# A change to a kernel

A Trainium2 kernel in raw Bass. Each change is traced through the code before it is run; then its result is given, and at the end why.

## The inputs

From the reference program:

~~~python
kernel_name = 'mk_sandwich_d4_jaxref_r8_53e42c'
~~~

The reference program's inputs, by name, type and shape:

~~~text
L0_attn_x: float32 [2, 1024, 512]
L0_attn_Wq: float32 [512, 16, 32]
L0_attn_bq: float32 [16, 32]
L0_attn_Wk: float32 [512, 16, 1]
L0_attn_bk: float32 [16, 1]
L0_attn_Wv: float32 [512, 16, 1]
L0_attn_bv: float32 [16, 1]
L0_ffn_gate_w: float32 [1792, 512]
L0_ffn_gate_su: float32 [1792, 4]
L0_ffn_gate_sv: float32 [4, 512]
L0_ffn_up_w: float32 [1792, 512]
L0_ffn_up_su: float32 [1792, 4]
L0_ffn_up_sv: float32 [4, 512]
L0_ffn_down_w: float32 [512, 1792]
L0_ffn_down_su: float32 [512, 4]
L0_ffn_down_sv: float32 [4, 1792]
L1_attn_Wqkv: float32 [512, 544]
L1_attn_Wo: float32 [512, 512]
L1_ffn_sign: float32 [512, 512]
L1_ffn_scale: float32 []
L2_attn_in_proj_w: float32 [10304, 512]
L2_attn_conv_weight: float32 [6144, 4]
L2_attn_conv_bias: float32 [6144]
L2_attn_dt_bias: float32 [64]
L2_attn_A_log: float32 [64]
L2_attn_D: float32 [64]
L2_attn_norm_weight: float32 [4096]
L2_attn_out_proj_w: float32 [512, 4096]
L2_ffn_scaling0: float32 [512]
L2_ffn_scaling2: float32 [512]
L2_ffn_scaling4: float32 [512]
L2_ffn_bias: float32 [512]
L2_ffn_w1_bits: int32 [512, 512]
L2_ffn_w3_bits: int32 [512, 512]
L3_attn_Wqkv: float32 [512, 384]
L3_attn_bqkv: float32 [384]
L3_attn_Wo: float32 [128, 512]
L3_attn_bo: float32 [512]
L3_ffn_gate_qweight: int32 [64, 1376]
L3_ffn_gate_scales: float16 [4, 1376]
L3_ffn_gate_zeros: int32 [4, 172]
L3_ffn_up_qweight: int32 [64, 1376]
L3_ffn_up_scales: float16 [4, 1376]
L3_ffn_up_zeros: int32 [4, 172]
L3_ffn_down_qweight: int32 [172, 512]
L3_ffn_down_scales: float16 [11, 512]
L3_ffn_down_zeros: int32 [11, 64]
~~~

## The kernel

This version passes the check below. Parts that the changes do not touch are left out, as marked.

~~~python
from contextlib import ExitStack, contextmanager
import numpy as np
import concourse.bass as bass
from concourse import mybir
F32 = mybir.dt.float32
F16 = mybir.dt.float16
I32 = mybir.dt.int32
ALU = mybir.AluOpType
ACT = mybir.ActivationFunctionType
AXX = mybir.AxisListType.X
ds = bass.ds
P = 128
TOK = 2048
NT = TOK // P
NB = 2
TPB = NT // NB
# ... lines 17 to 20 left out
KT = C // P
# ... lines 22 to 26 left out
RANK = 4
# ... lines 28 to 49 left out
def loop(eng, n, *tallies):
    outside = [(t.base, t.off) for t, _ in tallies]
# ... lines 52 to 59 left out
def build(nc, A, start=0, stop=8):
    yb = 1 if start == 0 else 0
    ctx = ExitStack()
    with ctx:
# ... lines 64 to 78 left out
        arena = sb("arena", [P, 38100], F32)
        def carve(at, shape, dt):
            n = int(np.prod(shape))
            words = n if dt in (F32, I32) else n // 2
            v = arena[:, at // 4:at // 4 + words]
# ... lines 84 to 248 left out
        for c in range(4):
            for k in range(KT):
                for m, (h_, l_) in enumerate(((gh, gl), (uh, ul))):
# ... lines 252 to 268 left out
        def steps0():
            steps, made = [], 0
            def chunk(n=1):
                nonlocal made
                for _ in range(n):
# ... lines 274 to 308 left out
            for g in range(NG):
# ... lines 310 to 319 left out
                if g + 1 < NG:
                    add(after, 1, ("qkv", g + 1))
                    for q, part in enumerate(ATTN0[1:]):
# ... lines 323 to 335 left out
                chunk(len(chunks))
                steps += [("tile", g, j) for j in range(GT)]
            return steps
        STEPS0 = steps0()
        w1_rk = sem("w1_rk")
        w1_raw = [sem(f"w1_raw{q}") for q in range(RAW1)]
        w1_fac = sem("w1_fac")
        w1_made = sem("w1_made")
        w1_ps = sem("w1_ps")
        w_eff = sem("w_eff")
        w_hi = sem("w_hi")
        w_lo = sem("w_lo")
        gate_ready = sem("gate_ready")
        up_ready = sem("up_ready")
        silu_ok = sem("silu_ok")
        hid_ok = sem("hid_ok")
        hid_hi = sem("hid_hi")
        hid_lo = sem("hid_lo")
        H2, D2 = 32, 16
        QR = 3 * D2
        HALF = 64
        a2_qs = carve(0, [H2 // 2, TPB * P], F16)
        a2_p = carve(65536, [8, 4 * P], F32)
        a2_wh = carve(122880, [KT, 544], F16)
        a2_wl = carve(127232, [KT, 544], F16)
        a2_oh = carve(90624, [KT, C], F16)
        a2_ol = carve(94720, [KT, C], F16)
        a2_qh = carve(98816, [KT, GW], F16)
        a2_ql = carve(102912, [KT, GW], F16)
        a2_ks = [carve(107008, [TPB * P], F16), carve(133664, [TPB * P], F16)]
        a2_kh = carve(109056, [TPB * P], F16)
        a2_kl = carve(111104, [TPB * P], F16)
        VW = 32
        a2_v = [carve(119072, [TPB, VW], F32), carve(135712, [TPB, VW], F32)]
        a2_mx = carve(90112, [2, 2, H2], F32)
        a2_z = carve(120096, [P], F16)
        a2_p2 = carve(81920, [4, 4 * P], F32)
        a2_ps = [a2_p[:, 0:4], a2_p[:, 4:8], a2_p2]
        a2_ac = [carve(120352, [4 * P], F32), carve(131584, [4 * P], F32)]
        a2_ar = carve(113696, [H2, D2], F32)
        a2_ah = carve(115744, [KT, P], F16)
        a2_al = carve(116768, [KT, P], F16)
        a2_mt = carve(117920, [P], F16)
        a2_rd = carve(118176, [H2], F32)
        a2_cm = carve(32768, [2, 3, P], F16)
        a2_raw = carve(131584, [2, 544], F32)
        a2_rwo = carve(65536, [KT, C], F32)
        a2_in = sem("a2_in")
        a2_whi = sem("a2_whi")
        a2_wlo = sem("a2_wlo")
        a2_khi = sem("a2_khi")
        a2_qhi = sem("a2_qhi")
        a2_dma = sem("a2_dma")
        a2_ms = sem("a2_ms")
        a2_md = sem("a2_md")
        a2_mc = sem("a2_mc")
        a2_mrow = sem("a2_mrow")
        a2_s = sem("a2_s")
        a2_e = sem("a2_e")
        a2_pv = sem("a2_pv")
        a2_ev = sem("a2_ev")
        a2_at = sem("a2_at")
        a2_o = sem("a2_o")
        a2_tr = sem("a2_tr")
        a2_thi = sem("a2_thi")
        a2_tlo = sem("a2_tlo")
        WITHIN2 = (4, 6, 8, 10)
        LAST1 = 3
        KDMA, HDMA = 3 * 2, 3 * 8
        QDMA = KDMA + HDMA * 2
        def max_units(t):
            n = (t + 1) * P
            units = []
            for first, w in ((0, min(n, 512)), (512, n - 512)):
                if w > 0:
                    units += [(g * (H2 // 2) + h, 512 // w, first, w) for h in range(0, H2 // 2, 512 // w)
                              for g in range(2)]
            return units
        def masks2(half, part):
            v = a2_cm[half * HALF:(half + 1) * HALF, (half + part) % 2]
# ... lines 416 to 422 stand in the diff
                 ("x_scale", 19), ("x_norm", 20), ("x", 21), ("hi", 22), ("lo", 23))
        LEAD2 = 7
# ... lines 425 to 454 stand in the diff
            return ring, when
        RING2, WHEN2 = plan2()
        AT2 = {piece: r for r, piece in enumerate(RING2)}
        DONE2 = [max(r for r, piece in enumerate(RING2) if piece[:2] == ("max", p)) for p in range(NT)]
        def tails2():
            at, s = {}, 0
            for p in range(NT - 1):
                s = max(first2[p + 1], s + 23 if p else 0)
                for what, j in TAIL2:
                    at.setdefault(s + j, []).append((what, p))
            return at
        TAILS2 = tails2()
        def steps2():
            steps, r, rows, slot3 = [], 0, 0, -1
            for p, (b, t) in enumerate(SEQ2):
                for i in range(units2[p]):
                    now = first2[p] + i
                    if now > max(TAILS2) and slot3 < WITHIN3 and (now - max(TAILS2)) % 4 == 0:
                        steps.append(("ffn", slot3))
                        slot3 += 1
                    if p == 13 and i == 0:
                        steps.append(("ffn_weights", 0))
                    if p >= EARLY4 and i == 0:
                        steps.append(("piece", p - EARLY4))
# ... lines 479 to 485 stand in the diff
                        steps.append(("tile", p))
                    steps.append(("score", p, i))
                    if i % 4 == 2:
                        if i >= 4:
                            steps.append(("value", p, i // 4 - 1))
                            if i // 4 == t + 1:
                                steps.append(("evacuate", p, 0))
                        elif p:
                            steps.append(("value", p - 1, 2 * SEQ2[p - 1][1] + 1))
                            steps.append(("evacuate", p - 1, 1))
                    steps += TAILS2.get(now, [])
            p = NT - 1
            assert max(TAILS2) < first2[NT]
            steps += [("value", p, 2 * SEQ2[p][1] + 1), ("evacuate", p, 1)]
            ahead = [what for what, _ in TAIL2[:8]]
            for n in range(slot3, len(ENTRY3) + 4):
                steps.append(("ffn", n))
                if n in (LAST3 + 1, LAST3 + 2):
                    steps.append(("piece", NT - EARLY4 + n - LAST3 - 1))
                if n == LAST3 + 3:
                    steps.append(("dt_weights", 0))
                for _ in range(2 if n < LAST3 - 2 else len(ahead)):
                    if ahead:
                        steps.append((ahead.pop(0), p))
            return steps
        EARLY4 = NT - 6
        WITHIN3, LAST3 = 7, 12
        ENTRY3 = list(range(LAST3)) + [None] + list(range(LAST3, NT))
        FIRST3 = NT - 1
        def steps3(t):
            steps = []
            has = lambda e: 0 <= e < len(ENTRY3)
            if has(t - 3):
                steps.append(("hi", t - 3))
            steps.append(("stats", t))
            if has(t - 3):
                steps.append(("lo", t - 3))
            if has(t + 1) and ENTRY3[t + 1] is not None:
                steps.append(("y", t + 1))
            if has(t):
                steps += [("y_scale", t), ("y_norm", t)]
            if has(t - 2):
                steps += [("x_scale", t - 2), ("x_norm", t - 2)]
            if has(t):
                steps.append(("add", t))
            if has(t - 2):
                steps.append(("x_turn", t - 2))
            return steps
        def tile3(e):
            b, t = SEQ2[NT - 1 if ENTRY3[e] is None else ENTRY3[e]]
            return b * TPB + t
        def bank3(e):
            return ps_m if ENTRY3[e] is None else psum[:, e % 2, :]
        STEPS2 = steps2()
        slots2 = [st for st in STEPS2 if st[0] in ("score", "row")]
        SLOT2 = {st: e for e, st in enumerate(slots2)}
        group2 = [first2[p] // 4 for p in range(NT)]
        def paired2():
            left, unit, half = {}, {}, 1
            for what, p, *u in STEPS2:
                if what == "score":
                    half = u[0] % 2
                elif what == "ring" and RING2[p][0] == "max":
                    q, n = RING2[p][1:]
                    rest = left.setdefault(q, list(max_units(SEQ2[q][1])))
                    other = [m for m in rest if m[2] == rest[0][2] and m[0] // (H2 // 2) != half]
                    unit[q, n] = other[0] if other else rest[0]
                    rest.remove(unit[q, n])
                    half = unit[q, n][0] // (H2 // 2)
            return unit
        UNIT2 = paired2()
        s3_raw = carve(122880, [KT, C], F32)
        s3_h = carve(98816, [KT, C], F16)
        s3_l = carve(102912, [KT, C], F16)
        s3_s = carve(122400, [8], F32)
        s3_in = sem("s3_in")
        s3_scale = sem("s3_scale")
        s3_w = sem("s3_w")
        s3_sp = sem("s3_sp")
        s3_eps = sem("s3_eps")
        HS, PS, GS, KC = 64, 64, 8, 4
# ... lines 567 to 628 left out
        m4_wlo = sem("m4_wlo")
# ... lines 630 to 735 left out
        S6 = TPB * P
# ... lines 737 to 750 left out
        a6_ph = carve(57360, [TPB, P], F16)
        a6_pl = carve(59408, [TPB, P], F16)
# ... lines 753 to 788 left out
        def sp_l0_attn(sp):
# ... lines 790 to 792 left out
            row = lambda n, w: A[n].rearrange("a b -> (a b)").rearrange("(o n) -> o n", o=1).broadcast_to([P, w])
            sp.dma_start(b0q.rearrange("p d h -> p (d h)"), row("L0_attn_bq", C)).then_inc(a0_in, 16)
            sp.dma_start(b0[:, D0:2 * D0], row("L0_attn_bk", D0)).then_inc(a0_in, 16)
            sp.dma_start(b0[:, 2 * D0:], row("L0_attn_bv", D0)).then_inc(a0_in, 16)
        def sp_l0(sp):
            load_x(sp, 0)
            sp.wait_ge(w1_made, 2)
            for m, (wide, narrow) in enumerate((("gate_suT", "gate_sv"), ("up_suT", "up_sv"), ("down_sv", "down_suT"))):
                for part in range(3):
                    rows = slice(32 * part + RANK * m, 32 * part + RANK * (m + 1))
                    sp.dma_start(fac_w[rows, :], A[wide]).then_inc(w1_fac, 16)
                    sp.dma_start(fac_n[rows, m, :], A[narrow]).then_inc(w1_fac, 16)
            for i, (m, k, cols, _, _) in enumerate(chunks):
# ... lines 806 to 914 left out
        def rank(pe, i):
            m, k, cols, _, _ = chunks[i]
# ... lines 917 to 1053 left out
                elif what == "maxima":
                    dve.wait_ge(a0_ex, n + 1)
                    nc.vector.tensor_tensor(pv0, lg0, qkv0[:, :, 2 * D0:].unsqueeze(2).broadcast_to([P, GT, D0, D0]),
                                            ALU.mult)
                    ch.mark(nc.vector.tensor_reduce(sm0, lg0, AXX, ALU.add))
                elif what == "weights":
                    ch.wait(ch())
                    nc.vector.reciprocal(sm0, sm0)
                    ch.link(nc.vector.tensor_reduce(o0, pv0, AXX, ALU.add))
                    ch.link(nc.vector.tensor_tensor(o0, o0, sm0, ALU.mult))
                    ch.link(nc.vector.tensor_reduce(sc0[:, 0, :], o0, AXX, ALU.add))
                    ch.mark(nc.vector.tensor_scalar(sc0[:, 0, :], sc0[:, 0, :], 1.0 / D0, None, ALU.mult))
                elif what == "means":
                    ch.wait(ch())
                    ch.link(nc.vector.tensor_tensor(o0, o0, sc0[:, 0, :].unsqueeze(2).broadcast_to([P, GT, D0]),
                                                    ALU.subtract))
                    ch.link(nc.vector.tensor_tensor(sq0, o0, o0, ALU.mult))
                    ch.link(nc.vector.tensor_reduce(sc0[:, 3, :], sq0, AXX, ALU.add))
                    nc.vector.tensor_scalar(sc0[:, 1, :], sc0[:, 3, :], 1.0 / D0, float(EPS), ALU.mult,
                                            ALU.add).then_inc(a0_var, 1)
                elif what == "add":
                    dve.wait_ge(a0_var, 2 * n + 2)
                    ch.link(nc.vector.tensor_tensor(o0, o0, sc0[:, 2, :].unsqueeze(2).broadcast_to([P, GT, D0]), ALU.mult))
                    for j in range(GT):
                        xv = x[:, n * GT + j, :].rearrange("p (d h) -> p d h", h=H0)
                        v = nc.vector.tensor_tensor(xv, xv, o0[:, j, :].unsqueeze(2).broadcast_to([P, D0, H0]), ALU.add)
                    v.then_inc(x_sd0, 1)
                elif what == "up":
                    g, f = n, f[0]
                    i = g * F0 + f
                    dve.wait_ge(up_ready, i + 1)
                    dve.wait_ge(silu_ok, i + 1)
                    if f >= 2:
                        dve.wait_ge(hid_lo, i - 1)
                    nc.vector.scalar_tensor_tensor(out=hd1[:, f % 2, :], in0=ps_g[:, 2 * (f % 2) + 1, :], scalar=ACTS / WS,
                                                   in1=sg1[:, f % 2, :], op0=ALU.mult, op1=ALU.mult).then_inc(hid_ok, 1)
                    if f:
                        dve_l0_low(dve, g, f - 1)
                    if g == 1 and f in WITHIN2:
                        k = WITHIN2.index(f)
                        dve.wait_ge(a2_whi, k + 1)
                        nc.vector.scalar_tensor_tensor(out=a2_wl[:, k, :], in0=a2_raw[:, k % 2, :], scalar=WS,
                                                       in1=a2_wh[:, k, :], op0=ALU.mult, op1=ALU.subtract).then_inc(a2_wlo, 1)
                elif what == "hidden":
                    dve_l0_low(dve, n, F0 - 1)
                elif what == "carry":
                    Tail.dve_lo(dve, entry0("tail", n * GT + GT - 1), n * GT + GT - 1)
                elif what == "tile":
                    j = f[0]
                    i = n * GT + j
                    e = entry0("tail", i)
                    Tail.dve_y_stats(dve, ch, i, j, y_psum(j))
                    Tail.dve_y_scale(dve, ch, i, j)
                    Tail.dve_add(dve, i, i, j)
                    Tail.dve_x(dve, ch, i, e, i, j)
                    if j:
                        Tail.dve_lo(dve, e - 1, i - 1)
        def dve_l0_low(dve, g, f):
            dve.wait_ge(hid_hi, g * F0 + f + 1)
            nc.vector.tensor_tensor(hid_l[:, f, :], hd1[:, f % 2, :], hid_h[:, f, :], ALU.subtract).then_inc(hid_lo, 1)
        def sp_l1_attn(sp):
            sp.wait_ge(w_lo, len(chunks))
            for k in range(KT):
                if k >= 2:
                    sp.wait_ge(a2_wlo, k - 1)
                sp.dma_start(a2_raw[:, k % 2, :], A["L1_attn_Wqkv"][k * P:(k + 1) * P, :]).then_inc(a2_in, 16)
            arena_free(sp, 2)
            sp.dma_start(a2_rwo, A["L1_attn_Wo"].rearrange("(k p) n -> p k n", p=P)).then_inc(a2_in, 16)
            for half in range(2):
                sp.dma_start(a2_qs[row_group(half, QR, 2)], A["alibi_q"][half]).then_inc(a2_in, 16)
                for b in range(NB):
                    sp.dma_start(a2_ks[b][row_group(half, QR, 3)], A["alibi_k"]).then_inc(a2_in, 16)
            sp.dma_start(a2_cm, A["masks"]).then_inc(a2_in, 16)
            held = []
            for what, p, *u in STEPS2:
                if what == "ring":
                    piece = RING2[p]
                    if piece == ("kp", 1, 1):
                        k_rows(sp, p, 1)
                    elif piece == ("qp", 0, 1, KT - 1):
# ... lines 1134 to 1145 stand in the diff
                        sp.dma_start(s3_s[:, 0:1], A["L1_ffn_scale"].broadcast_to([P, 1])).then_inc(s3_scale, 16)
                    sp.wait_ge(a2_e, SLOT2[what, p] + 3)
                    t = SEQ2[p][1]
                    sp.dma_start(a2_qs[QR + 2:HALF + QR + 3:HALF, :, t * P:(t + 1) * P], a2_mt[0:H2]).then_inc(a2_mrow, 16)
                    if held:
                        q_rows(sp, held.pop(), 1)
        def k_rows(eng, r, b):
            eng.wait_ge(a2_md, r + 3)
            for rep, src in enumerate((a2_kh, a2_kl, a2_kh)):
                for half in range(2):
                    eng.dma_start(a2_ks[b][row_group(half, rep * D2, D2)], src[0:D2]).then_inc(a2_dma, 16)
        def q_rows(eng, r, gg, heads=range(8)):
            eng.wait_ge(a2_md, r + 3)
            for h in heads:
                for rep, src in enumerate((a2_qh, a2_qh, a2_ql)):
                    eng.dma_start(a2_qs[row_group(h // 4, rep * D2, D2), h % 4:H2 // 2:4, gg * GW:(gg + 1) * GW],
                                 src[h * D2:(h + 1) * D2]).then_inc(a2_dma, 16)
        def pool_l1_attn(pool):
            s = 2 - start
            pool.wait_ge(consts_ok, 5)
            for what, p, *u in STEPS2:
                if what == "y_sd":
                    q = p % 2
                    pool.wait_ge(y_mv, p + (NT * (s - yb) + 1))
                    nc.gpsimd.tensor_tensor(rs[:, 0, q, 0:1], sd[:, 0, q:q + 1], epsc[:, 4:5], ALU.pow).then_inc(y_sd, 1)
                elif what == "x_sd":
                    q = p % 2
                    pool.wait_ge(x_mv, p + (NT * (s + 1) + 1))
                    nc.gpsimd.tensor_tensor(rs[:, 1, q, 0:1], sd[:, 1, q:q + 1], epsc[:, 4:5], ALU.pow).then_inc(x_sd, 1)
                elif what == "ffn":
                    pool_l1_ffn(pool, p)
        def pe_l1_attn(pe):
            s = 2 - start
            pe.wait_ge(a2_wlo, KT)
            pe.wait_ge(xt_ok, NT * s + TPB)
            def key_unit(out, b, gg):
                cols = slice(b * (TPB * P) + gg * GW, b * (TPB * P) + (gg + 1) * GW)
                for k in range(KT):
                    last = three(pe, out[0:D2, :], a2_wh[:, k, C:C + D2], a2_wl[:, k, C:C + D2],
                                 xt_hi[:, k, cols], xt_lo[:, k, cols], k == 0, k == KT - 1)
                return last
            def value_unit(out, b):
                for t in range(TPB):
                    tok = slice(b * (TPB * P) + t * P, b * (TPB * P) + (t + 1) * P)
                    for k in range(KT):
                        last = three(pe, out[:, t * D2:(t + 1) * D2], xt_hi[:, k, tok], xt_lo[:, k, tok],
                                     a2_wh[:, k, C + D2:], a2_wl[:, k, C + D2:], k == 0, k == KT - 1)
                return last
            def query_unit(out, b, gg, f):
                cols = slice(b * (TPB * P) + gg * GW, b * (TPB * P) + (gg + 1) * GW)
                fc = slice(f * P, (f + 1) * P)
                for k in range(KT):
                    last = three(pe, out, a2_wh[:, k, fc], a2_wl[:, k, fc], xt_hi[:, k, cols], xt_lo[:, k, cols],
                                 k == 0, k == KT - 1)
                return last
            def max_unit(out, p, u):
                b, t = SEQ2[p]
                if u == 0 and p == 0:
                    pe.wait_ge(a2_in, 16 * 12)
                if u == 0 and t in (0, 4):
                    pe.wait_ge(a2_dma, 16 * (b * QDMA + (KDMA + HDMA if t == 0 else QDMA)))
                h0, heads, c, w = UNIT2[p, u]
                half = h0 // (H2 // 2)
                rows = row_group(half, 0, QR + 2)
                diag = c + w == (t + 1) * P
                if diag:
                    by_head = out.rearrange("p (a w) -> p a w", w=512 // heads)
                    for part in range(2):
                        unit, above, below = masks2(half, part)
                        n = P - part * HALF
                        nc.tensor.matmul(by_head[:, :, w - n:w], unit,
                                         above[:, P - n:].unsqueeze(1).broadcast_to([HALF, heads, n]),
                                         start=(part == 0), stop=False, skip_group_check=True)
                for a in range(heads):
                    last = nc.tensor.matmul(out[:, a * w:(a + 1) * w], a2_qs[rows, h0 % (H2 // 2) + a, t * P:(t + 1) * P],
                                            a2_ks[b][rows, c:c + w], start=not diag, stop=True, skip_group_check=True)
                return last
            def score_unit(p, i):
                b, t = SEQ2[p]
                k, h4 = i // 4 % (t + 1), i // 4 // (t + 1) * 4 + i % 4
                e = SLOT2["score", p, i]
                pe.wait_ge(a2_e, max(e, 2))
                out = psum[:, 3 + e % 3, :]
                rows = row_group(h4 % 2, 0, QR + 3)
                last = nc.tensor.matmul(out, a2_ks[b][rows, k * P:(k + 1) * P],
                                        a2_qs[rows, h4 // 2 * 4:h4 // 2 * 4 + 4, t * P:(t + 1) * P], start=True,
                                        stop=(k < t), skip_group_check=(k == t))
                if k == t:
                    for part in range(2):
                        unit, above, below = masks2(h4 % 2, part)
                        n = HALF + part * HALF
                        last = nc.tensor.matmul(out.rearrange("p (h q) -> p h q", h=4)[:, :, 0:n], unit,
# ... lines 1238 to 1240 left out
            def value_units(p, g):
                b, t = SEQ2[p]
                pe.wait_ge(a2_e, SLOT2["score", p, 4 * g + 3] + 3)
# ... lines 1244 to 1248 left out
            for what, p, *u in STEPS2:
                if what == "ring":
                    kind, *piece = RING2[p]
# ... lines 1252 to 1255 left out
                    if RING2[p] == ("kp", 1, 0):
                        pe.wait_ge(xt_ok, NT * (s + 1))
                    make = {"kp": key_unit, "vp": value_unit, "qp": query_unit, "max": max_unit}[kind]
                    make(psum[:, p % 3, :], *piece).then_inc(a2_ms, 1)
                elif what == "row":
                    e = SLOT2[what, p]
                    pe.wait_ge(a2_e, max(e, 2))
                    if SEQ2[p][1] > 3:
                        pe.wait_ge(a2_mc, sum(t > 3 for _, t in SEQ2[:p + 1]))
                    else:
                        pe.wait_ge(a2_md, DONE2[p] + 3)
# ... lines 1267 to 1270 left out
                elif what == "score":
                    score_unit(p, *u)
                elif what == "value":
                    b, t = SEQ2[p]
                    if p == b * TPB and u[0] == 0:
                        pe.wait_ge(a2_md, AT2["vp", b] + 3)
# ... lines 1277 to 1314 left out
        def act_l1_attn(act):
            s = 2 - start
            act.sem_inc(a2_e, 2)
            for what, p, *u in STEPS2:
                if what == "ring" and p == LAST1:
                    Tail.act_hi(act, NT * (s + 1) - 1, NT - 1)
                if what == "ring" and RING2[p] == ("vp", 0):
                    q_rows(act, AT2["qp", 0, 0, KT - 1], 0, range(6, 8))
                    k_rows(act, AT2["kp", 0, 1], 0)
                    act.wait_ge(a2_in, 16 * 12)
                    nc.scalar.activation(a2_oh, a2_rwo, ACT.Copy, scale=WS).then_inc(a2_whi, 1)
                if what == "ring":
                    kind, *piece = RING2[p]
                    bank = psum[:, p % 3, :]
                    if kind == "kp":
                        b, gg = piece
# ... lines 1331 to 1335 left out
                    elif kind == "qp":
                        b, gg, f = piece
# ... lines 1338 to 1341 left out
                elif what == "row":
# ... lines 1343 to 1347 left out
                elif what == "score":
# ... lines 1349 to 1356 left out
                elif what == "evacuate":
                    half, t = u[0], SEQ2[p][1]
# ... lines 1359 to 1368 left out
                elif what == "x_norm":
                    b, t = SEQ2[p]
                    Tail.act_x_norm(act, p + NT * (s + 1), b * TPB + t, p)
                elif what == "hi":
                    b, t = SEQ2[p]
                    act.wait_ge(x_tr, p + (NT * (s + 1) + 1))
                    nc.scalar.activation(xt_hi[:, :, ds((b * TPB + t) * P, P)], ps_m.rearrange("p (k c) -> p k c", k=KT),
# ... lines 1376 to 1378 left out
                elif what == "piece":
# ... lines 1380 to 1384 left out
        def dve_l1_attn(dve, ch):
# ... lines 1386 to 1393 left out
            for what, p, *u in STEPS2:
                if what == "ring" and p == LAST1:
                    Tail.dve_lo(dve, NT * (s + 1) - 1, NT - 1)
                if what == "ring":
                    kind, *piece = RING2[p]
                    bank = psum[:, p % 3, :]
                    if kind == "max":
                        q, unit = piece
                        h0, heads, c, w = UNIT2[q, unit]
# ... lines 1403 to 1406 left out
                    elif kind == "vp":
                        dve.wait_ge(a2_ms, p + 1)
                        nc.vector.tensor_scalar(a2_v[piece[0]][:, :, 0:D2],
                                                bank[:, 0:TPB * D2].rearrange("p (t d) -> p t d", t=TPB), 1.0 / WS, None,
                                                ALU.mult).then_inc(a2_md, 1)
                        if piece[0] == 0:
# ... lines 1413 to 1415 left out
                    elif kind == "kp":
                        kps += 1
                        dve.wait_ge(a2_khi, kps)
                        w = slice(piece[1] * GW, (piece[1] + 1) * GW)
# ... lines 1420 to 1422 left out
                    else:
                        qps += 1
                        dve.wait_ge(a2_qhi, qps)
                        f = piece[2]
                        nc.vector.scalar_tensor_tensor(out=a2_ql[:, f, :], in0=bank, scalar=0.25 / WS, in1=a2_qh[:, f, :],
                                                       op0=ALU.mult, op1=ALU.subtract).then_inc(a2_md, 1)
                elif what == "row" and SEQ2[p][1] > 3:
                    dve.wait_ge(a2_md, DONE2[p] + 3)
# ... lines 1431 to 1458 left out
                elif what == "add":
                    i, q = SEQ2[p][0] * TPB + SEQ2[p][1], p % 2
# ... lines 1461 to 1472 left out
                elif what == "lo":
                    i = SEQ2[p][0] * TPB + SEQ2[p][1]
# ... lines 1475 to 1479 left out
                elif what == "piece":
# ... lines 1481 to 1630 left out
        def sp_piece(sp, i):
            q = FIRST4[i]
            wi = A["m4_wi"].rearrange("g q p n -> p (g q) n")
            sp.dma_start(m4_raw[:, i // 7:i // 7 + 1, 0:SW], wi[:, q:q + 1, :]).then_inc(m4_ri[i // 7], 16)
        def sp_l2_attn(sp):
            sp.wait_ge(a2_at, 2 * NT)
            sp.wait_ge(m4_wlo, 6 + 2)
            for i in (6, 7):
                sp_piece(sp, i)
            row = lambda n: A[n].rearrange("(o n) -> o n", o=1).broadcast_to([P, HS])
            sp.dma_start(m4_dr, A["m4_dt"]).then_inc(m4_cin, 16)
            sp.dma_start(m4_db, row("L2_attn_dt_bias")).then_inc(m4_cin, 16)
            sp.dma_start(m4_na, row("L2_attn_A_log")).then_inc(m4_cin, 16)
# ... lines 1644 to 1648 left out
            def fetch(q, src, at, w):
                sp.dma_start(m4_raw[:, q % 2:q % 2 + 1, 0:w], src[:, ds(at, 1), :]).then_inc(m4_ri[q % 2], 16)
# ... lines 1651 to 1654 left out
            def group(gi):
                for q in range(KT):
                    sp.wait_ge(m4_wlo, gi * QS + (QI + q + 1))
                    fetch(q, wo, gi * KT + q, C)
                if not is_last(gi):
                    sp.wait_ge(m4_nwk, gi + 1)
                    sp.dma_start(m4_pn.unsqueeze(1), A["m4_par"][:, ds(gi + 1, 1), :]).then_inc(m4_pi, 16)
                    for q in range(QI):
                        sp.wait_ge(m4_wlo, gi * QS + (QS + q + 1))
# ... lines 1664 to 1684 left out
        def dve_piece(dve, gi, j):
# ... lines 1686 to 1691 left out
            nc.vector.scalar_tensor_tensor(out=m4_wl[:, wc[0], wc[1]], in0=raw, scalar=w, in1=m4_wh[:, wc[0], wc[1]],
                                           op0=ALU.mult, op1=ALU.subtract).then_inc(m4_wlo, 1)
# ... lines 1694 to 1698 left out
        def dve_first_piece(dve, i):
            q = FIRST4[i]
            if i == 0:
                dve.sem_inc(m4_wlo, 2)
            dve.wait_ge(m4_whi, i + 1)
            w = slice(q // KT * SW, (q // KT + 1) * SW)
            nc.vector.scalar_tensor_tensor(out=m4_wl[:, q % KT, w], in0=m4_raw[:, i // 7, :], scalar=WS,
                                           in1=m4_wh[:, q % KT, w], op0=ALU.mult, op1=ALU.subtract).then_inc(m4_wlo, 1)
# ... lines 1707 to 1995 left out
        def stepped(dve, gi, j):
# ... lines 1997 to 2000 left out
            for q, d in enumerate((m4_dtp, m4_dt2)):
# ... lines 2002 to 2182 left out
        def in_proj(pe, gi, x, q):
            if x == 0 and q == 0:
                pe.wait_ge(m4_wlo, gi * QS + ((QI if isinstance(gi, int) and gi == 0 else KT) + 2))
            if x == 0 and q == 5:
                pe.wait_ge(m4_wlo, gi * QS + (QI + 2))
# ... lines 2188 to 2193 left out
        def decay_sums(pe, gi):
            pe.wait_ge(m4_fk, decay_task(gi) + 1)
            for n, a in enumerate((m4_ah, m4_al)):
# ... lines 2197 to 2255 left out
        def out_proj(pe, gi, j, after=None):
# ... lines 2257 to 2264 left out
            if j == 0:
                pe.wait_ge(m4_wlo, gi * QS + (QS + 2))
# ... lines 2267 to 2272 left out
        def late_steps():
# ... lines 2274 to 2285 left out
            def weights(n):
                for _ in range(n):
# ... lines 2288 to 2384 left out
        def sp_late(sp):
            sp.wait_ge(m4_ok, GS * CG + 1)
            row = lambda n, a, w: A[n][a:a + w].rearrange("(o n) -> o n", o=1).broadcast_to([P, w])
# ... lines 2388 to 2391 left out
            sp.dma_start(s5_s4, row("L2_ffn_scaling4", 0, C)).then_inc(s5_in, 16)
            sp.dma_start(s5_b, row("L2_ffn_bias", 0, C)).then_inc(s5_in, 16)
# ... lines 2394 to 2396 left out
            sp.dma_start(a6_bo, row("L3_attn_bo", 0, C)).then_inc(a6_in, 16)
# ... lines 2398 to 2406 left out
        def pool_late(pool, ch):
            less = {}
            pool.wait_ge(x_back, 32)
            for what, u, *f in STEPS5:
# ... lines 2411 to 2423 left out
                elif what == "w_part":
# ... lines 2425 to 2433 left out
                    else:
                        rows, view, high, low = part7(u)
# ... lines 2436 to 2455 left out
        def act_late(act):
            for what, u, *f in STEPS5:
# ... lines 2458 to 2502 left out
                elif what == "w_open":
# ... lines 2504 to 2506 left out
                    rows, view, _, _ = part7(u)
# ... lines 2508 to 2665 left out
        def pe_late(pe):
            pe.wait_ge(m4_ok, GS * CG + 1)
            for what, u, *f in STEPS5:
# ... lines 2669 to 2731 left out
                elif what == "scores":
                    b, tok = u // TPB, slice(u * P, (u + 1) * P)
# ... lines 2734 to 2745 left out
                elif what == "turn":
# ... lines 2747 to 2749 left out
                    for k in range(TPB):
# ... lines 2751 to 2753 left out
                elif what == "value":
                    b = u // TPB
                    pe.wait_ge(a6_tlo, u + 1)
                    for k in range(TPB):
                        last = three(pe, psum[:, pair(u), 0:P], a6_vh[:, b * TPB + k, :], a6_vl[:, b * TPB + k, :],
                                     a6_ph[:, k, :], a6_pl[:, k, :], k == 0, k == TPB - 1)
# ... lines 2760 to 2785 left out
        def loads7(i):
            return sum(KT if m < 2 else 1 for m, c, rows in pieces7[i % 2:i + 1:2])
        def zeros_in7(i):
            return sum(16 if m < 2 else 32 for m, c, rows in pieces7[i % 2:i + 1:2])
        def part7(i):
            m, c, rows = pieces7[i]
            n = rows * 8
            if m < 2:
                at, w = blocks7[c]
                return n, (lambda t: t[:, 0:KT * w].rearrange("p (k n) -> p k n", k=KT)), (g7, u7)[m][:, :, at:at + w], None
            return n, (lambda t: t[0:n, 0:C]), d7h[0:n, c, :], d7l[0:n, c, :]
        def sp_l3_ffn(sp):
# ... lines 2798 to 2800 left out
            for i, (m, c, rows) in enumerate(pieces7):
# ... lines 2802 to 2804 left out
                if m < 2:
                    at, w = blocks7[c]
                    for k in range(KT):
                        src = qw[16 * k:16 * k + 16, at:at + w].unsqueeze(1).broadcast_to([16, 8, w])
                        sp.dma_start(q7[:, i % 2, k * w:(k + 1) * w], src).then_inc(q7_in[i % 2], 16)
                else:
                    src = qw[16 * c:16 * c + rows, :].unsqueeze(1).broadcast_to([rows, 8, C])
                    sp.dma_start(q7[0:rows * 8, i % 2, 0:C], src).then_inc(q7_in[i % 2], 16)
                if i >= 2:
                    sp.wait_ge(w_eff, W7 + i - 1)
                if m < 2:
                    zs = zeros7_gu[m * KT:(m + 1) * KT, at // 2:(at + w) // 2].unsqueeze(0).broadcast_to([P, KT, w // 2])
# ... lines 2817 to 2844 left out
        def pe_l3_ffn(pe):
# ... lines 2846 to 2859 left out
            for n in range(N7):
# ... lines 2861 to 2866 left out
                for m, (mat, ready) in enumerate(((g7, gate_ready), (u7, up_ready))):
# ... lines 2868 to 2924 left out
        def dve_l3_ffn(dve, ch):
# ... lines 2926 to 2955 left out
            def piece(i):
# ... lines 2957 to 2966 left out
            for n in range(N7 + 2):
# ... lines 2968 to 2983 left out
                if n in BESIDE7:
                    piece(BESIDE7[n])
# ... lines 2986 to 3017 left out
        def _(sp):
# ... lines 3019 to 3029 left out
        def _(pool):
# ... lines 3031 to 3042 left out
        def _(pe):
# ... lines 3044 to 3053 left out
        def _(act):
# ... lines 3055 to 3065 left out
        def _(dve):
# ... lines 3067 to 3126 left out
def lay_out(i):
    t = lambda a: np.ascontiguousarray(np.asarray(a).T)
    cols = lambda a: np.ascontiguousarray(np.asarray(a).reshape(-1, P).T)
    return {
# ... lines 3131 to 3139 left out
        **{f"L3_ffn_{m}_{w}": i[f"L3_ffn_{m}_{w}"] for m in ("gate", "up", "down")
# ... lines 3141 to 3149 left out
def kernel(**inputs):
# ... lines 3151 to 3154 left out
    A = {k: nc.dram_tensor(k, a.shape, mybir.dt.from_np(a.dtype), kind="ExternalInput").ap()
         for k, a in arrays.items()}
    A["out"] = nc.dram_tensor("out", (2, 1024, 512), F32, kind="ExternalOutput").ap()
    build(nc, A)
    return run_bass_kernel_spmd(nc, [arrays], core_ids=[0]).results[0]["out"]
~~~

## The check

Each version is built for the chip and then run in the instruction-level simulator with its race detector on. The run must end, and the outputs must be finite and agree with the reference within bounds. A version can fail by a data race, a semaphore race, a deadlock, NaN or inf, wrong values, a read of memory that it has not written, or a refusal by the build. The simulator fills memory that was never written with NaN and refuses most reads of bytes that still belong to an earlier tile. The race detector takes semaphore waits and drains, with what follows from them, as order. Queue order serves between TensorE's matmuls and transposes, except in the row-tile case below; on another engine it does not order a compute instruction's write after an earlier compute instruction's read, whatever the distance. It also counts as data races, when nothing orders them, two engines on one PSUM bank and 32-partition quadrant, reads included; two matmuls from different row tiles of one tiling mode into one bank and quadrant; and two Pool instructions in which different Q7 cores both read or both write the same 16 partitions, the cores being counted from each operand's start partition. A wait on an engine's compute instruction covers its earlier compute instructions. Most reads of SBUF or PSUM bytes last written under another tensor's name are refused, padding included.

## Change 1, to the kernel above

~~~diff
--- before.py
+++ after.py
@@ -416,7 +416,7 @@
             return v[:, 0, :], v[:, 1, :], v[:, 2, :]
         def row_group(half, first, n):
             return slice(half * HALF + first, half * HALF + first + n)
-        SEQ2 = [(0, t) for t in range(TPB)] + [(1, t) for t in (0, 3, 1, 4, 2, 5, 6, 7)]
+        SEQ2 = [(0, t) for t in range(TPB)] + [(1, t) for t in (0, 3, 2, 1, 4, 5, 6, 7)]
         POS2 = {b * TPB + t: p for p, (b, t) in enumerate(SEQ2)}
         TAIL2 = (("heads0", 1), ("o0", 2), ("heads1", 4), ("o1", 5), ("turn", 7), ("turn_hi", 8), ("turn_lo", 9),
                  ("project", 11), ("y_stats", 13), ("y_sd", 14), ("y_scale", 15), ("y_norm", 16), ("add", 17), ("x_sd", 18),
@@ -425,30 +425,29 @@
         units2 = [8 * (t + 1) for _, t in SEQ2]
         first2 = [sum(units2[:p]) for p in range(NT + 1)]
         def plan2():
-            ring, when = [], []
-            def feed(p, at):
-                us = max_units(SEQ2[p][1])
-                for u in range(len(us)):
-                    ring.append(("max", p, u))
-                    when.append(at(u, len(us)))
-            for piece in [("qp", 0, 0, f) for f in range(KT)] + [("kp", 0, 0), ("kp", 0, 1), ("vp", 0)]:
-                ring.append(piece)
-                when.append(-1)
-            feed(0, lambda u, n: -1)
-            for p in range(NT - 1):
-                b, t = SEQ2[p]
-                start, n = first2[p] - LEAD2, units2[p]
-                if p == TPB - 1:
-                    pieces = [("kp", 1, 0), ("kp", 1, 1)] + [("qp", 1, 0, f) for f in range(KT)] + [("vp", 1)]
-                    for i, piece in enumerate(pieces):
-                        ring.append(piece)
-                        when.append(first2[p] + 3 * i)
-                    start, n = start + n - 8, 8
-                if (b, t) in ((0, 1), (1, 3)):
-                    for f in range(KT):
-                        ring.append(("qp", b, 1, f))
-                        when.append(first2[p] + 2 * f)
-                feed(p + 1, lambda u, m: start + (u + 1) * n / m)
+            ring = []
+            def feed(units, start, n):
+                for i, unit in enumerate(units):
+                    ring.append((max(0, start + (i + 1) * n / len(units)), unit))
+            of_tile = lambda p: [("max", p, u) for u in range(len(max_units(SEQ2[p][1])))]
+            for piece in [("qp", 0, 0, f) for f in range(KT)] + [("kp", 0, 0), ("kp", 0, 1), ("vp", 0)] + of_tile(0):
+                ring.append((-1, piece))
+            for f in range(KT):
+                ring.append((first2[1] + 2 * f, ("qp", 0, 1, f)))
+            for p in range(TPB - 1):
+                feed(of_tile(p + 1), first2[p] - LEAD2, units2[p])
+            for i, piece in enumerate([("kp", 1, 0), ("kp", 1, 1)] + [("qp", 1, 0, f) for f in range(KT)]):
+                ring.append((first2[TPB - 2] + 6 * i, piece))
+            last = TPB - 1
+            ring.append((first2[last] + 3, ("vp", 1)))
+            feed(of_tile(last + 1) + of_tile(last + 2) + of_tile(last + 3), first2[last] - LEAD2, units2[last])
+            for f in range(KT):
+                ring.append((first2[last + 1] + f, ("qp", 1, 1, f)))
+            feed(of_tile(last + 4), first2[last + 1] - LEAD2, 4 * LEAD2)
+            far = [unit for p in range(last + 5, NT) for unit in of_tile(p)]
+            feed(far, first2[last + 1] + 3 * LEAD2, first2[NT - 1] - first2[last + 1] - 4 * LEAD2)
+            ring.sort(key=lambda entry: entry[0])
+            when, ring = [at for at, _ in ring], [unit for _, unit in ring]
             for r in range(len(ring) - 2, -1, -1):
                 if ring[r][0] == "max":
                     when[r] = min(when[r], when[r + 1] - 1 / 1.6 if ring[r + 1][0] == "max" else when[r])
@@ -479,7 +478,7 @@
                     while r < len(RING2) and (WHEN2[r] <= now or RING2[r] == ("max", p, RING2[r][-1])):
                         steps.append(("ring", r))
                         r += 1
-                    while rows < NT and DONE2[rows] < r and (rows <= p or now >= first2[p + 1] - LEAD2 + 1):
+                    while rows < NT and DONE2[rows] < r and (rows <= p or DONE2[rows] + 3 < r):
                         steps.append(("row", rows))
                         rows += 1
                     if i == 0:
@@ -1134,12 +1133,13 @@
                         held.append(p)
                     elif piece[0] == "qp" and piece[3] == KT - 1:
                         q_rows(sp, p, piece[2], range(8) if piece[1] else range(6))
+                elif what == "score" and p + 1 >= EARLY4 and u[0] == units2[p] - LEAD2:
+                    if p + 1 < NT:
+                        if p + 1 > EARLY4:
+                            sp.wait_ge(m4_wlo, p + 1 - EARLY4 + 2)
+                        sp_piece(sp, p + 1 - EARLY4)
                 elif what == "row":
-                    if p >= EARLY4:
-                        if p > EARLY4:
-                            sp.wait_ge(m4_wlo, p - EARLY4 + 2)
-                        sp_piece(sp, p - EARLY4)
-                    if p == 11:
+                    if p == 12:
                         sp.wait_ge(a2_md, AT2["qp", 1, 1, KT - 1] + 3)
                         sp.wait_ge(a2_dma, 16 * 2 * QDMA)
                         sp.dma_start(s3_raw, A["L1_ffn_sign"].rearrange("(k p) n -> p k n", p=P)).then_inc(s3_in, 16)
~~~

### Trace

1. The hunks, in order.
   - `SEQ2`: positions 8..15 go from t = 0,3,1,4,2,5,6,7 to 0,3,2,1,4,5,6,7. `units2`, `first2` and every p-indexed table follow.
   - `plan2`: ring pieces get times and are sorted; `("qp",0,1,f)`, the batch-1 pieces and the maxima move. Touches ring banks `psum[:, p % 3, :]`, `a2_mx`, `a2_qs`, `a2_qh/ql`, `a2_kh/kl`, `a2_ms`, `a2_md`, `a2_dma`.
   - `steps2`: an early row goes out once `DONE2[rows] + 3 < r`, no longer at `first2[p + 1] - LEAD2 + 1`. Touches `a2_mx`, `a2_mt`, `a2_e`, `a2_mrow`.
   - `sp_l1_attn`: `sp_piece` moves from rows 10..15 to score steps of p = 9..14; the `s3_raw` load goes from row 11 to row 12. Touches `m4_raw`, `m4_ri`, `m4_wlo`, `s3_raw`.

2. Tables. `units2` is 8,16,24,32,40,48,56,64 for batch 0, then 8,32,24,16,40,48,56,64. So `first2` is 0,8,24,48,80,120,168,224,288,296,328,352,368,408,456,512,576. `max_units` lengths by t: 8,16,32,32,40,48,64,64. Tiles 12..15 are t = 4..7, which the new order keeps last.

3. Does `a2_dma` keep its counting order? `KDMA` = 6, `HDMA` = 24, `QDMA` = 54. Ring order remains kp(0), qp(0,0), qp(0,1), kp(1) at 168 and 174, qp(1,0) at 180..198, qp(1,1) at 288..291. Tile 8's first maximum is due at 217.9 and waits for 54 + 30 = 84. qp(1,1) follows it in PE order, and `q_rows` waits `a2_md, r + 3`, so its DMAs cannot fill that count. Tile 12 is t = 4, due at 309.9, and waits for 108, after qp(1,1). Batch 0's t = 4 (tile 4, about 41.8) waits for 54, with the held qp(0,1) released at the next row step, row 2, no later than step 24. This closes.

4. Does `q_rows` for (1,1) overwrite `a2_qs` columns still read by tile (0,7)? Its last piece is at 291, and PE has issued all tile 7 scores before step 288. `a2_md` follows `a2_ms` from PE, whose matmuls complete in program order. The batch-1 max rows for t = 0, 3, 2 written during tile 7 hit columns whose batch-0 scores are finished. Closed.

5. Do the maxima finish before their tile? Tiles 8..10 hold 72 units over 217..281. Tile 11 has 16 over 281..309. The far list has 40+48+64+64 = 216 units over 309..505, so tiles 12..15 end near 345, 389, 447 and 505, ahead of 368, 408, 456 and 512. Closed.

6. `s3_raw` (122880..131072) covers `a2_wh` and part of `a2_wl`. Row 12 comes near 349, after qp(1,1) in the SP's own order, so the waits for `AT2["qp",1,1,KT-1] + 3` and `16 * 2 * QDMA` can be met. vp(1) at 227 precedes qp(1,1) in the ring, so the last reader of those weights is covered. Closed.

7. `sp_piece(0)` goes out in p = 9 at u = 25; pieces 1..5 in p = 10..14, each waiting `m4_wlo` for i + 2. The DVE's low part for piece i-1 is at position p, i = 0, an earlier step, so the wait is reachable and slot 0 of `m4_raw` is free of piece i-1. The address of `m4_raw` is in left-out lines, so its first fill is not judged.

8. `a2_mx` is `[2, 2, H2]`: as many slots as two tiles times two key chunks need. Tile q+2 therefore appears to reuse tile q's slot. Question: is row q always issued before a maximum of tile q+2? In mid-program a row goes out at most a few ring entries after `DONE2`, and the tile between has at least 8 units (tile 8). Rows 7, 8, 9 and later are safe. The start needs a hand run.

9. Start, tile 1: `feed(of_tile(1), -7, 8)` gives max(0, -7 + 0.5(i+1)): fourteen zeros, then 0.5 and 1. Tile 2: `feed(of_tile(2), 1, 16)` gives 1.5, 2.0, up to 17 for 32 units. The qp(0,1,f) pieces sit at 8, 10, 12, 14. Sorting puts units 0..12 of tile 2 (1.5..7.5) directly after tile 1 and before qp f = 0; unit 13 at 8.0 comes after it, as the sort is stable.

10. The pull-back loop then runs over that run. Unit 12 stays at 7.5 because a qp follows. Each earlier unit becomes min(own, next - 0.625). Unit 0 becomes 7.5 - 12 × 0.625 = 0.0 exactly. Tile 1's last unit drops to -0.625 and those before it lower still.

11. `steps2` at p = 0, i = 0, now = 0: the ring loop takes all entries with `WHEN2[r] <= 0`. That is the seven opening pieces, all 8 units of tile 0, all 16 of tile 1 and `("max", 2, 0)`. Only afterwards does the row loop append `("row", 0)`. So a maximum of tile 2 comes before row 0 on every engine.

12. In the earlier plan the four qp entries stood before tile 2's units and held them until step 14, long after row 0. That queue position gave the order: the DVE's reduction follows `a2_ms` from PE, and PE had already finished row 0. The new sort removes it.

13. Consequence. PE issues max(2,0), which increments `a2_ms`, then row 0, which waits `a2_md, DONE2[0] + 3` and reads tile 0's maxima. The DVE may, on that `a2_ms`, reduce max(2,0) into the same even slot. The row's wait covers tile 0's results only, so nothing printed orders that write after the PE read. The engines run independently, per the Trainium skill's architecture page; only a semaphore orders them.

14. Could the DVE hold max(2,0) for row 0 by a wait on `a2_e`? The lines of its max branch between `UNIT2[q, unit]` and `vp` are left out. Such a wait would not deadlock, since PE's row 0 needs no result of max(2,0). The earlier plan needed no such wait, because PE order already supplied it.

15. No ring bank trouble follows: the ring uses banks 0..2 and scores and rows use 3..5. Row 1 first meets `DONE2[1] + 3 < r` at now = 2, well before tile 3.

16. Ranking. The one fault found is the startup inversion in steps 9 to 13: the DVE overwrites a tile-0 maximum in `a2_mx` while PE's row 0 may be reading it. A changed maximum might mostly cancel in the softmax, but the race detector needs only the unordered pair. The forecast is a data race, with the remaining doubt resting on the left-out lines of the DVE max branch.

Verdict before the run: it fails with a data race (chance of passing: 33 in 100).

### Result

The version failed with a data race.

~~~text
RaceCondition: Single-core race (core 0)
WRITE(arena) without proper synchronization with prior op READ(arena) which is PE instruction #2730, but this WRITE is only synchronized with PE instructions through #2729.
Prior Instruction I-6406 :  PE Matmult wait:S[a2_md]>=17 out=[dt.float32@psum_set+1536:[[4096, 32], [1, 128]]] in=[dt.float32@ident_set:[[128, 128], [1, 128]], dt.float32@arena_set+22528:[[38100, 128], [1, 32]]] start_tensor_calc=True stop_tensor_calc=True is_transpose=True tile_size=(128, 32) tile_position=(0, 0)  update:S[a2_s]++1
Current Instruction I-28152 : DVE TensorReduce wait:S[a2_ms]>=32 out=[dt.float32@arena_set+22528:[[38100, 128], [1, 1]]] in=[dt.float32@psum_set+512:[[4096, 128], [384, 1], [1, 384]]] op=AluOpType.max axis=AxisListType.X  update:S[a2_md]++1
~~~

## Trying a fix

Step 11 found it: `("max", 2, 0)` is ring entry 7 + 8 + 16 = 31, hence the DVE's `a2_ms` 32; the PE transpose waiting `a2_md` 17 is row 0, `DONE2[0]` = 14. Both touch word 22528, `a2_mx`. The ring loop must stop at tile `rows + 2`.

~~~diff
--- before.py
+++ after.py
@@ -476,5 +476,6 @@
                     if p >= EARLY4 and i == 0:
                         steps.append(("piece", p - EARLY4))
-                    while r < len(RING2) and (WHEN2[r] <= now or RING2[r] == ("max", p, RING2[r][-1])):
+                    while (r < len(RING2) and RING2[r][:2] != ("max", rows + 2)
+                           and (WHEN2[r] <= now or RING2[r] == ("max", p, RING2[r][-1]))):
                         steps.append(("ring", r))
                         r += 1
~~~

At step 0 the ring stops at r = 31, row 0 follows, and `("max", 2, 0)` goes out at step 1, so its `a2_ms` count covers the PE's read. Any later stop lasts one step, since tile `rows + 1` has at least 8 units and satisfies `DONE2[rows] + 3 < r`. `SLOT2` and `UNIT2` are rebuilt from the steps. The doubt is a second fault hidden so far, above all the first fill of `m4_raw`, whose address is left out. Chance of passing: 77 in 100.

The patched version passed the check.

The pass confirms the ring guard as a repair of the startup order; the patched version was not run on a chip. The patch cures the fault: row 0 now precedes `("max", 2, 0)` in every engine's steps. It gives up only an early issue of that entry, one step later, and keeps the change. Another place is `plan2`, with that entry's time kept above 0. The doubt over `m4_raw` met no error.

## Why change 1 failed

Only semaphores order engines, as the skill's architecture page has it, and unsynced access to one memory is a real hazard. The DVE's wait on `a2_ms` covers PE only up to the matmul that raised it, so, with no other wait between the two, the row must stand ahead of that matmul. Before the change, the `("qp", 0, 1, f)` entries in front of tile 2 saw to that.

On a chip row 0 could take a wrong maximum; not run, and its effect on the output is not settled.

The trace in hindsight. The forecast was right. Steps 9 to 11 decided it, and their counts hold: the sort, the pull-back to 0.0 and the row appended after the batch.

Step 3 misstates one detail: it puts kp(0) in front of qp(0,0), while `plan2` lists the `("qp", 0, 0, f)` entries first; the count of 30 takes in both, so its conclusion stands. Steps 8 and 13 inferred the slot reuse from the shape `[2, 2, H2]` with the row and reduce lines left out; the two equal addresses in the message confirm it. Step 14 left open a guarding wait in the omitted DVE branch; the message shows that nothing orders the pair. Step 16's remark that a changed maximum "might mostly cancel" was a guess and stays unsettled. Step 7's address of `m4_raw` stays unprinted, and only the patched version's pass speaks for it.

To carry over. To carry over, when a change re-times or sorts a schedule that all engines replay, recompute each step's batch, the first included, and check that each reader of a reused slot is a compute instruction still issued, on the producer's engine, before the compute instruction whose semaphore releases the slot's next writer, or that another wait or a drain orders that writer after the reader.
